# A change to a kernel

A Trainium2 kernel in raw Bass. Each change is traced through the code before it is run; then its result is given, and at the end why.

## The inputs

From the reference program:

~~~python
kernel_name = 'mk_vit_tower_cls_d2_tok_img768_r4_f303fc'
~~~

The reference program's inputs, by name, type and shape:

~~~text
x: float32 [64, 3, 84, 84]
cls_tok: float32 [1, 1, 192]
L0_tok_stem_w: float32 [96, 3, 4, 4]
L0_tok_stem_b: float32 [96]
L0_tok_bn1_g: float32 [96]
L0_tok_bn1_b: float32 [96]
L0_tok_bn1_m: float32 [96]
L0_tok_bn1_v: float32 [96]
L0_tok_off_w: float32 [32, 96, 4, 4]
L0_tok_off_b: float32 [32]
L0_tok_dcn_w: float32 [192, 96, 4, 4]
L0_tok_dcn_b: float32 [192]
L0_tok_bn2_g: float32 [192]
L0_tok_bn2_b: float32 [192]
L0_tok_bn2_m: float32 [192]
L0_tok_bn2_v: float32 [192]
L0_attn_qkv_weight: float32 [576, 192]
L0_attn_proj_weight: float32 [192, 192]
L0_ffn_w1: float32 [768, 192]
L0_ffn_b1: float32 [768]
L0_ffn_alpha_w1: float32 [768]
L0_ffn_alpha_a1: float32 [192]
L0_ffn_w2: float32 [192, 768]
L0_ffn_b2: float32 [192]
L0_ffn_alpha_w2: float32 [192]
L0_ffn_alpha_a2: float32 [768]
L1_attn_qkv_w: float32 [576, 192]
L1_attn_qkv_b: float32 [576]
L1_attn_out_w: float32 [192, 192]
L1_attn_out_b: float32 [192]
L1_attn_rel_pos_emb: float32 [33, 16]
L1_ffn_Ws: float32 [192, 8]
L1_ffn_bs: float32 [8]
L1_ffn_W1: float32 [8, 192, 768]
L1_ffn_b1: float32 [8, 768]
L1_ffn_W2: float32 [8, 768, 192]
L1_ffn_b2: float32 [8, 192]
~~~

## The kernel

This version passes the check below. Parts that the changes do not touch are left out, as marked.

~~~python
import numpy as np
import concourse.bass as bass
from concourse import mybir
from contextlib import ExitStack
F32 = mybir.dt.float32
BF16 = mybir.dt.bfloat16
U32 = mybir.dt.uint32
I32 = mybir.dt.int32
ALU = mybir.AluOpType
ACT = mybir.ActivationFunctionType
AX = mybir.AxisListType
B, CIN, IMG = 64, 3, 84
KP = 4
G1 = IMG // KP
PIX = G1 * G1
G2 = (G1 - KP) // KP + 1
POS = G2 * G2
TOK = POS + 1
TAPS = KP * KP
C1, D = 96, 192
IPT = 4
NT = B // IPT
TT = IPT * TOK
TP = IPT * POS
PK = 111
NK = 4
PIXP = NK * PK
H, DH = 12, 16
KC = 96
FF, FM = 768, 6
E = 8
NREL, MAXREL = 2 * TOK - 1, 16
NS = (B * TOK + E * 127) // 128
EPS = 1e-5
SLOPE = 0.01
MAGIC = 12582912.0
def view(ap, dims, off=0, whole=False):
    return bass.AP(ap.tensor, ap.offset + off, ([] if whole else [list(ap.ap[0])]) + [list(d) for d in dims])
def build(nc, io, out, debug_stage=None):
    ctx = ExitStack()
    with ctx:
        def sb(name, shape, dt=F32, scope=ctx):
            return scope.enter_context(nc.sbuf_tensor(name, shape, dt))
        def sem(name):
            return ctx.enter_context(nc.semaphore(name))
        psum = ctx.enter_context(nc.psum_tensor("psum", [128, 8, 512], F32))
        bank = [psum[:, i, :] for i in range(8)]
        ident = sb("ident", [128, 128])
# ... lines 49 to 71 left out
        zeros = sb("zeros", [128, D])
        tick = sb("tick", [1, 1])
        wr = sb("wr", [KC + 1, 2, E])
        tk = ExitStack()
# ... lines 76 to 78 left out
        posbase = sb("posbase", [TP, 2 * TAPS], scope=tk)
        notcls = sb("notcls", [1, TT], scope=tk)
        clsmat = sb("clsmat", [TT, D], scope=tk)
        wstem = sb("wstem", [49, C1], scope=tk)
        bn1 = sb("bn1", [49, 4, C1], scope=tk)
        inv1 = sb("inv1", [49, C1], scope=tk)
        shift1 = sb("shift1", [1, C1], scope=tk)
        woff = sb("woff", [C1, TAPS, 2 * TAPS], scope=tk)
        wdcn = sb("wdcn", [C1, TAPS, D], scope=tk)
        bn2 = sb("bn2", [C1, 5, D], scope=tk)
        inv2 = sb("inv2", [C1, D], scope=tk)
        bnw = sb("bnw", [C1, D], scope=tk)
        ala2 = sb("ala2", [128, FF], scope=tk)
        ala1 = sb("ala1", [128, D], scope=tk)
        alw2 = sb("alw2", [128, D], scope=tk)
        alw1c = sb("alw1c", [128, FM], scope=tk)
        alw1 = sb("alw1", [KC, FF], scope=tk)
        raw2 = sb("raw2", [128, FM, D], scope=tk)
        raw1 = sb("raw1", [KC, 2, FF], scope=tk)
        shift2 = sb("shift2", [1, D], scope=tk)
        xcol = [sb(f"xcol{u}", [49, IPT, PIXP], scope=tk) for u in range(2)]
        leak = [sb(f"leak{i}", [PK, NK * C1], scope=tk) for i in range(2)]
        hpix = [sb(f"hpix{u}", [PK, IPT, NK, C1], scope=tk) for u in range(2)]
        hch = sb("hch", [C1, TAPS, TP], scope=tk)
        pxy = sb("pxy", [TP, 2 * TAPS], scope=tk)
        dist = sb("dist", [TP, 2 * TAPS, G1], scope=tk)
        tent = sb("tent", [TP, 2 * TAPS, G1], scope=tk)
        wmap = [sb(f"wmap{i}", [TP, PIXP], scope=tk) for i in range(4)]
        wmapT = [sb(f"wmapT{u}", [PK, NK, TAPS, TP], scope=tk) for u in range(2)]
        samp = sb("samp", [C1, TAPS, IPT, TOK], scope=tk)
# ... lines 109 to 184 left out
        par_in = sem("par_in")
        x_in = [sem(f"x_in{u}") for u in range(2)]
        pool_const = sem("pool_const")
        bn_pow = sem("bn_pow")
        fold = sem("fold")
        par_ready = sem("par_ready")
        stem_ready = sem("stem_ready")
        leak_ready = sem("leak_ready")
        hpix_ready = sem("hpix_ready")
        tr_ready = sem("tr_ready")
        tr_evac = sem("tr_evac")
        off_ready = sem("off_ready")
        pxy_ready = sem("pxy_ready")
        dist_ready = sem("dist_ready")
        abs_ready = sem("abs_ready")
        tent_ready = sem("tent_ready")
        wmap_ready = sem("wmap_ready")
        samp_ready = sem("samp_ready")
        samp_evac = sem("samp_evac")
# ... lines 204 to 217 left out
        S = {k: sem(k) for k in names}
# ... lines 219 to 222 left out
        TG = IPT + TAPS
        stem_ps = [bank[2], bank[3]]
        samp_ps = [bank[4], bank[5]]
        off_ps = bank[6][:TP, 0:2 * TAPS]
        dcn_ps = bank[7][:TT, 0:D]
        small = [(ident, "ident"), (iota21, "iota21"), (base, "base"), (off_bias, "off_b"), (notcls, "notcls"),
                 (wstem, "stem_rows"), (woff, "off_w"), (wdcn, "dcn_w")]
        NPAR = len(small) + 2 + IPT
# ... lines 231 to 233 left out
        NW = len(weights)
# ... lines 235 to 237 left out
        NL = len(late) + 2
        NQ = IPT * (TOK * H * NREL)
        scr = nc.dram_tensor("rel_scratch", [NT, NQ], F32).ap()
        xs = nc.dram_tensor("slots_in", [NS * 128, D], F32).ap()
        ys = nc.dram_tensor("slots_out", [NS * 128, D], F32).ap()
        def bcast(name, dst):
            src = io[name]
            if src.shape[0] == 1 and dst.shape[0] > 1:
                n = int(np.prod(src.shape))
                return bass.AP(src.tensor, 0, [[0, dst.shape[0]], [1, n]])
            return src
        FINAL = NT
        block = ctx.enter_context(nc.Block())
        def load_x(eng, t, u):
            eng.dma_start(xcol[u][1:49, :, :], io["xcol"][bass.ds(t, 1), :, :, :]).then_inc(x_in[u], 16)
        @block.sync
        def _(sp):
            load_x(sp, 0, 0)
            for dst, name in small:
                src = io[name]
                if name == "off_b":
                    src = bass.AP(src.tensor, src.offset, [[0, TP], [1, 2 * TAPS]])
                sp.dma_start(dst[:], src).then_inc(par_in, 16)
            sp.dma_start(bn1[:], bass.AP(io["bn1"].tensor, 0, [[0, 49], [1, 4 * C1]])).then_inc(par_in, 16)
            sp.dma_start(bn2[:], bass.AP(io["bn2"].tensor, 0, [[0, C1], [1, 5 * D]])).then_inc(par_in, 16)
            load_x(sp, 1, 1)
            sp.wait_ge(pool_const, 1)
            for i in range(IPT):
                sp.dma_start(clsmat[TOK * i:TOK * i + 1, :], io["cls"]).then_inc(par_in, 16)
            for dst, name in quant:
                sp.dma_start(dst[:], bcast(name, dst)).then_inc(S["quant_in"], 16)
            sp.wait_ge(stem_ready, IPT)
            load_x(sp, 2, 0)
            with sp.Fori(1, NT - 3, 2) as t1:
                for u in (1, 0):
                    t = t1 + (1 - u)
                    sp.wait_ge(stem_ready, IPT * t + IPT)
                    load_x(sp, t + 2, u)
            sp.wait_ge(stem_ready, IPT * (NT - 3) + IPT)
            load_x(sp, NT - 1, 1)
            for dst, name in weights:
                sp.dma_start(dst[:], bcast(name, dst)).then_inc(S["wt_in"], 16)
            sp.wait_ge(S["ms_small"], 2)
            sp.dma_start(xs.rearrange("(j p) d -> p j d", p=128), view(zeros[:], [[0, NS], [1, D]])).then_inc(S["zero_in"], 16)
            sp.wait_ge(h0_ready, NT)
            for dst, name in late:
                sp.dma_start(dst[:], bcast(name, dst)).then_inc(S["attn_par"], 16)
            for u in range(2):
                sp.dma_start(ke[u][:, :, TOK:], io["rel_emb"]).then_inc(S["attn_par"], 16)
            for dst, name in ((w1, "e_w1"), (w2, "e_w2"), (eb2, "e_b2")):
                sp.dma_start(dst[:], io[name]).then_inc(S["moe_in"], 16)
            with sp.Fori(0, NT - 1, 2) as t0:
                for u in range(2):
# ... lines 291 to 294 left out
                for u in range(2):
                    t = t0 + u
                    sp.wait_ge(qr_out[u], 8 * t0 + 16)
                    for i in range(IPT):
                        sp.dma_start(rel[u][TOK * i:TOK * i + TOK, :, :],
                                     view(scr[bass.ds(t, 1), :], [[H * NREL - 1, TOK], [NREL, H], [1, TOK]],
                                          i * TOK * H * NREL + TOK - 1, whole=True)).then_inc(rel_in[u], 16)
            sp.wait_ge(S["scat_done"], 16 * NT)
            for j in range(2):
                sp.dma_start(xg[j][:], xs[128 * j:128 * j + 128, :]).then_inc(xg_in[j], 16)
            with sp.Fori(0, NS - 3, 2) as j0:
                for u in range(2):
                    sp.wait_ge(S["xgT_tr"], j0 + u + 1)
                    sp.dma_start(xg[u][:], xs[bass.ds((j0 + u + 2) * 128, 128), :]).then_inc(xg_in[u], 16)
                for u in range(2):
                    sp.wait_ge(S["y_evac"], j0 + u + 3)
                    sp.dma_start(ys[bass.ds((j0 + u) * 128, 128), :], yo[:, bass.ds(j0 + u, 1), :]).then_inc(y_out[u], 16)
            for u in range(2):
                sp.wait_ge(S["y_evac"], NS + u + 1)
# ... lines 314 to 319 left out
        def _(pool):
            g = nc.gpsimd
            g.memset(clsmat[:], 0.0).then_inc(pool_const, 1)
            g.memset(eps[:], EPS).then_inc(pool_const, 1)
            g.memset(mhalf[:], -0.5).then_inc(pool_const, 1)
            g.memset(samp[:, :, :, 0:1], 0.0).then_inc(pool_const, 1)
            for u in range(2):
                g.memset(xcol[u][0:1, :, :], 1.0).then_inc(pool_const, 1)
            for i in range(4):
                g.memset(wmap[i][:, PIX:PIXP], 0.0).then_inc(pool_const, 1)
            pool.wait_ge(S["quant_dve"], 4)
            c = S["quant_pool"]
            for n, (raw, al, q) in enumerate(((raw1, view(alw1[:], [[0, 2], [1, FF]]), wq1),
                                              (raw2, view(alw2[:], [[0, FM], [1, D]]), wq2))):
                g.tensor_tensor(raw[:], raw[:], al, ALU.mult).then_inc(c, 1)
                pool.wait_ge(c, 4 * n + 1)
                g.tensor_scalar(raw[:], raw[:], -8.0, 7.0, ALU.max, ALU.min).then_inc(c, 1)
                pool.wait_ge(c, 4 * n + 2)
                g.tensor_scalar(raw[:], raw[:], MAGIC, None, ALU.add).then_inc(c, 1)
                pool.wait_ge(c, 4 * n + 3)
                g.tensor_scalar(q[:], raw[:], -MAGIC, None, ALU.add).then_inc(c, 1)
            g.memset(zeros[:], 0.0).then_inc(S["ms_small"], 1)
            g.memset(ones[:], 1.0).then_inc(S["ms_small"], 1)
            pool.wait_ge(S["ms_small"], 2)
            def ln_root(i, t, u, mvt, rst):
                n = i * NT + t + 1
                pool.wait_ge(S["ln_stat"], n)
                g.tensor_tensor(rst[u][:], mvt[u][:, 1:2], eps[:TT, 0:1], ALU.add).then_inc(S["ln_eps"], 1)
                pool.wait_ge(S["ln_eps"], n)
                g.tensor_tensor(rst[u][:], rst[u][:], mhalf[:TT, 0:1], ALU.pow).then_inc(S["ln_rstd"], 1)
# ... lines 350 to 355 left out
            def attention(l):
                with pool.Fori(0, NT - 1, 2) as t0:
                    for u in range(2):
                        ln_root(2 * l, t0 + u, u, mv, rstd)
                    if l == 0:
                        for u in range(2):
                            n = t0 + u + 1
                            pool.wait_ge(S["hv_ready"], n)
                            g.tensor_tensor(hvar[u][:], hvar[u][:], epsdh[:], ALU.add).then_inc(S["hv_eps"], 1)
                            pool.wait_ge(S["hv_eps"], n)
                            g.tensor_tensor(hvar[u][:], hvar[u][:], mhalf[:TT, 0:2 * H], ALU.pow).then_inc(S["hrstd_ready"], 1)
                            pool.wait_ge(S["hrstd_ready"], n)
                            g.tensor_tensor(qmask[u][:], view(hvar[u][:], [[1, 2 * H], [0, IPT]]),
                                            view(maskdh[:], [[0, 2 * H], [1, IPT]]), ALU.mult).then_inc(S["qmask_ready"], 1)
                    for u in range(2):
                        n = l * NT + t0 + u + 1
                        if l == 0:
                            pool.wait_ge(S["qmask_ready"], n)
                        pool.wait_ge(S["cen_ready"], n)
                        m = (bmask if l else qmask[u])
                        g.tensor_tensor(kx[u], view(cen[u][:, H, :], [[DH, H], [0, IPT], [1, DH]]),
                                        view(m[:, H, :], [[IPT, H], [1, IPT], [0, DH]]), ALU.mult).then_inc(S["kx_ready"], 1)
            g.memset(epsdh[:], DH * EPS).then_inc(S["maskdh_ready"], 1)
            g.tensor_scalar(maskdh[:], mask[:], DH ** 0.5, None, ALU.mult).then_inc(S["maskdh_ready"], 1)
            pool.wait_ge(S["maskdh_ready"], 2)
# ... lines 381 to 402 left out
            for t in range(NT):
                g.indirect_dma_start(out=yg[:, t, :], out_offset=None, in_=ys,
                                     in_offset=bass.IndirectOffsetOnAxis(ap=slot[:, t:t + 1], axis=0)).then_inc(S["gath_done"], 16)
        @block.tensor
        def _(pe):
            mm = nc.tensor.matmul
            def front(t, u, first=False):
                pe.wait_ge(x_in[u], 16 if first else 8 * (t - u) + 16)
                for b in range(IPT):
                    if not (first and b < 2):
                        pe.wait_ge(hpix_ready, IPT * t + b - 1)
                    for k in range(NK):
                        m = mm(stem_ps[b % 2][:PK, k * C1:(k + 1) * C1], xcol[u][:, b, k * PK:(k + 1) * PK],
                               wstem[:, :], start=True, stop=True)
                    m.then_inc(stem_ready, 1)
                for b in range(IPT):
                    pe.wait_ge(hpix_ready, IPT * t + b + 1)
                    if not (first and b < 2):
                        pe.wait_ge(tr_evac, TG * t + b - 1)
                    for k in range(NK):
                        m = nc.tensor.transpose(bank[b % 2][:C1, k * PK:(k + 1) * PK], hpix[u][:, b, k, :],
                                                ident[:PK, :PK])
                    m.then_inc(tr_ready, 1)
                pe.wait_ge(tr_evac, TG * t + IPT)
                for k in range(TAPS):
                    m = mm(off_ps, hch[:, k, :], woff[:, k, :], start=(k == 0), stop=(k == TAPS - 1))
                m.then_inc(off_ready, 1)
            def turn_map(t, k):
                pe.wait_ge(wmap_ready, TAPS * t + k + 1)
                pe.wait_ge(tr_evac, TG * t + IPT + k - 1)
                for j in range(NK):
                    m = nc.tensor.transpose(bank[k % 2][:PK, j * TP:(j + 1) * TP],
                                            wmap[k % 4][:, j * PK:(j + 1) * PK], ident[:TP, :TP])
                m.then_inc(tr_ready, 1)
            def back(t, u, nxt):
                pe.wait_ge(tr_evac, TG * t + TG)
                for b in range(IPT):
                    if isinstance(t, int) and t == 0 and b < 2:
                        pass
                    else:
                        pe.wait_ge(samp_evac, IPT * t + b - 1)
                    for k in range(NK):
                        m = mm(samp_ps[b % 2][:C1, 0:TAPS * POS], hpix[u][:, b, k, :],
                               wmapT[u][:, k, :, b * POS:(b + 1) * POS], start=(k == 0), stop=(k == NK - 1))
                        if k == NK - 1:
                            m.then_inc(samp_ready, 1)
                        if nxt:
                            turn_map(t + 1, NK * b + k)
                pe.wait_ge(samp_evac, IPT * t + IPT)
                for k in range(TAPS):
                    mm(dcn_ps, view(samp[:, k, 0, 0:1], [[1, TT]]), wdcn[:, k, :], start=(k == 0), stop=False)
                mm(dcn_ps, notcls[:], shift2[:], start=False, stop=True).then_inc(dcn_ready, 1)
            pe.wait_ge(par_ready, 4)
            pe.wait_ge(pool_const, 10)
            front(0, 0, first=True)
            for k in range(TAPS):
                turn_map(0, k)
            front(1, 1)
            back(0, 0, True)
            with pe.Fori(1, NT - 1, 2) as t:
                for u in (1, 0):
                    front(t + (2 - u), 1 - u)
                    back(t + (1 - u), u, True)
            back(NT - 1, 1, False)
            tr = nc.tensor.transpose
            W = TOK + NREL
            pe.wait_ge(S["wt_in"], 16 * NW)
# ... lines 470 to 583 left out
            with pe.Fori(0, NS - 1, 2) as j0:
# ... lines 585 to 605 left out
                for u in range(2):
                    pe.wait_ge(S["hTa_evac"], j0 + u + 1)
                    pe.wait_ge(S["hTb_evac"], j0 + u + 1)
                    for k in range(FM):
                        mm(bank[4 * u + 1][:, 0:D], hT[u][:, k, :], w2[:, bass.ds(ex[u], 1), k, :], start=(k == 0), stop=False)
                    mm(bank[4 * u + 1][:, 0:D], ones[:], eb2[:, bass.ds(ex[u], 1), :], start=False, stop=True).then_inc(S["y_ready"], 1)
        @block.scalar
        def _(act):
            def front(t, u, first=False):
                for b in range(IPT):
                    act.wait_ge(stem_ready, IPT * t + b + 1)
                    if not (first and b < 2):
                        act.wait_ge(hpix_ready, IPT * t + b - 1)
                    nc.scalar.activation(leak[b % 2][:], stem_ps[b % 2][:PK, 0:NK * C1], ACT.Copy,
                                         scale=SLOPE).then_inc(leak_ready, 1)
                for b in range(IPT):
                    act.wait_ge(tr_ready, TG * t + b + 1)
                    for kh in range(KP):
                        m = nc.scalar.activation(
                            view(hch[:, KP * kh, b * POS:], [[TP, KP], [G2, G2], [1, G2]]),
                            view(bank[b % 2][:C1, kh * G1:], [[1, KP], [KP * G1, G2], [KP, G2]]), ACT.Copy)
                    m.then_inc(tr_evac, 1)
                act.wait_ge(dist_ready, t + 1)
                nc.scalar.activation(dist[:], dist[:], ACT.Abs).then_inc(abs_ready, 1)
                act.wait_ge(abs_ready, t + 1)
                nc.scalar.activation(tent[:], dist[:], ACT.Relu, bias=1.0, scale=-1.0).then_inc(tent_ready, 1)
            def turn_map(t, u, k):
                act.wait_ge(tr_ready, TG * t + IPT + k + 1)
                nc.scalar.activation(wmapT[u][:, :, k, :],
                                     view(bank[k % 2][:PK, 0:1], [[TP, NK], [1, TP]]), ACT.Copy).then_inc(tr_evac, 1)
            def back(t, u, nxt):
                for k in range(TAPS):
                    if nxt:
                        turn_map(t + 1, 1 - u, k)
                act.wait_ge(dcn_ready, t + 1)
                nc.scalar.activation(dleak[:], dcn_ps, ACT.Copy, scale=SLOPE).then_inc(dleak_ready, 1)
            front(0, 0, first=True)
            for k in range(TAPS):
                turn_map(0, 0, k)
            front(1, 1)
            back(0, 0, True)
            with act.Fori(1, NT - 1, 2) as t:
                for u in (1, 0):
                    front(t + (2 - u), 1 - u)
                    back(t + (1 - u), u, True)
            back(NT - 1, 1, False)
            def copy(dst, src):
                return nc.scalar.activation(dst, src, ACT.Copy)
            def attention(l):
                with act.Fori(0, NT - 1, 2) as t0:
                    for u in range(2):
                        act.wait_ge(S["xT_tr"], l * NT + t0 + u + 1)
                        copy(xT[u][0:KC, :, :], bank[4 * u][:KC, 0:2 * TT]).then_inc(S["xT_evac"], 1)
                    for u in range(2):
                        n = l * NT + t0 + u + 1
                        act.wait_ge(S["qkv_ready"], n)
                        if l:
                            copy(cen[u][:], bank[4 * u + 1][:TT, 0:2 * D]).then_inc(S["cen_ready"], 1)
                        copy(vsb[u][:], bank[4 * u + 2][:TT, 0:D]).then_inc(S["v_evac"], 1)
                        if not l:
                            act.wait_ge(S["cen_ready"], n)
                            nc.scalar.activation(view(px[u][:], [[1, 2 * D]]), cen[u][:], ACT.Square).then_inc(S["sq_ready"], 1)
                    for u in range(2):
                        n = l * NT + t0 + u + 1
                        act.wait_ge(S["qT_tr"], n)
                        copy(qT[u][:, 0:3, :], bank[4 * u][:, 0:3 * TT])
                        copy(qT[u][:, 3:6, :], bank[4 * u + 3][:, 0:3 * TT]).then_inc(S["qT_evac"], 1)
                        act.wait_ge(S["kT_ready"], n)
                        copy(ke[u][:, :, 0:TOK], view(bank[4 * u + 2][:, 256:], [[TOK, H // 2], [1, TOK]])).then_inc(S["ke_evac"], 1)
                    if l:
                        for u in range(2):
                            act.wait_ge(S["s_ready"], NT + t0 + u + 1)
                            copy(se[u][:], psum[:TT, 4 * u + 1:4 * u + 3, 0:H // 2 * (TOK + NREL)]).then_inc(S["se_ready"], 1)
                    for u in range(2):
                        act.wait_ge(S["sc_ready"], l * NT + t0 + u + 1)
                        nc.scalar.activation(prob[u][:], sc[u][:], ACT.Exp, scale=DH ** -0.5).then_inc(S["exp_ready"], 1)
                    for u in range(2):
                        act.wait_ge(S["pT_tr"], l * NT + t0 + u + 1)
                        for q in range(3):
                            m = copy(pT[u][:, 4 * q:4 * q + 4, :], bank[4 * u + (0, 3, 1)[q]][:TT, 0:4 * TT])
                        m.then_inc(S["pT_evac"], 1)
                    for u in range(2):
                        act.wait_ge(S["o_ready"], l * NT + t0 + u + 1)
                        copy(osb[u][:], bank[4 * u + 2][:TT, 0:D]).then_inc(S["o_evac"], 1)
                    for u in range(2):
                        act.wait_ge(S["oT_tr"], l * NT + t0 + u + 1)
                        copy(oT[u][0:KC, :, :], bank[4 * u][:KC, 0:2 * TT]).then_inc(S["oT_evac"], 1)
# ... lines 693 to 723 left out
        def _(dve):
            v = nc.vector
            def root(x, y, w, eps_, done, n, each=1):
                def step(ins):
                    nonlocal n
                    ins.then_inc(done, 1)
                    n = n + 1
                    dve.wait_ge(done, n)
                step(v.tensor_scalar(x, x, eps_, None, ALU.add))
                step(v.tensor_scalar(y.bitcast(I32), x.bitcast(I32), -0.5, float(0x5f3759df), ALU.mult, ALU.add))
                for _ in range(3):
                    step(v.scalar_tensor_tensor(w, y, -0.5, y, ALU.mult, ALU.mult))
                    step(v.tensor_tensor(w, w, x, ALU.mult))
                    step(v.scalar_tensor_tensor(y, w, 1.5, y, ALU.add, ALU.mult))
                return n
            dve.wait_ge(par_in, 16 * NPAR)
            n = root(bn1[:, 3, :], inv1[:], bnw[:49, 0:C1], EPS, bn_pow, 0)
            n = root(bn2[:, 3, :], inv2[:], bnw[:], EPS, bn_pow, n)
            v.tensor_tensor(inv1[:], inv1[:], bn1[:, 0, :], ALU.mult).then_inc(bn_pow, 1)
            v.tensor_tensor(inv2[:], inv2[:], bn2[:, 0, :], ALU.mult).then_inc(bn_pow, 1)
            dve.wait_ge(bn_pow, n + 2)
            v.tensor_tensor(wstem[:], wstem[:], inv1[:], ALU.mult).then_inc(fold, 1)
            v.tensor_tensor(wdcn[:], wdcn[:], view(inv2[:], [[0, TAPS], [1, D]]), ALU.mult).then_inc(par_ready, 1)
            v.tensor_tensor(shift1[:], bn1[0:1, 2, :], inv1[0:1, :], ALU.mult).then_inc(fold, 1)
            v.tensor_tensor(shift2[:], bn2[0:1, 4, :], bn2[0:1, 2, :], ALU.subtract).then_inc(fold, 1)
            v.tensor_tensor(posbase[:], base[:], off_bias[:], ALU.add).then_inc(par_ready, 1)
            dve.wait_ge(fold, 3)
            v.tensor_tensor(shift1[:], bn1[0:1, 1, :], shift1[:], ALU.subtract).then_inc(fold, 1)
            v.tensor_tensor(shift2[:], shift2[:], inv2[0:1, :], ALU.mult).then_inc(fold, 1)
            dve.wait_ge(fold, 5)
            v.tensor_tensor(wstem[0:1, :], wstem[0:1, :], shift1[:], ALU.add).then_inc(par_ready, 1)
            v.tensor_tensor(shift2[:], shift2[:], bn2[0:1, 1, :], ALU.add).then_inc(par_ready, 1)
            dve.wait_ge(par_ready, 4)
            dve.wait_ge(pool_const, 10)
            def front(t, u, first=False):
                for b in range(IPT):
                    dve.wait_ge(leak_ready, IPT * t + b + 1)
                    v.tensor_tensor(hpix[u][:, b, :, :], stem_ps[b % 2][:PK, 0:NK * C1], leak[b % 2][:],
                                    ALU.max).then_inc(hpix_ready, 1)
                dve.wait_ge(off_ready, t + 1)
                v.tensor_tensor(pxy[:], off_ps, posbase[:], ALU.add).then_inc(pxy_ready, 1)
                dve.wait_ge(pxy_ready, t + 1)
                v.tensor_tensor(dist[:], view(pxy[:], [[1, 2 * TAPS], [0, G1]]),
                                view(iota21[:], [[0, 2 * TAPS], [1, G1]]), ALU.subtract).then_inc(dist_ready, 1)
                dve.wait_ge(tent_ready, t + 1)
            def make_map(t, k):
                if k >= 4:
                    dve.wait_ge(tr_ready, TG * t + k + 1)
                v.tensor_tensor(view(wmap[k % 4][:], [[G1, G1], [1, G1]]),
                                view(tent[:, k, :], [[1, G1], [0, G1]]),
                                view(tent[:, TAPS + k, :], [[0, G1], [1, G1]]), ALU.mult).then_inc(wmap_ready, 1)
            def back(t, u, nxt):
                for b in range(IPT):
                    if nxt:
                        for k in range(NK):
                            make_map(t + 1, NK * b + k)
                    dve.wait_ge(samp_ready, IPT * t + b + 1)
                    v.tensor_copy(samp[:, :, b, 1:TOK],
                                  view(samp_ps[b % 2][:C1, 0:1], [[POS, TAPS], [1, POS]])).then_inc(samp_evac, 1)
                dve.wait_ge(dleak_ready, t + 1)
                v.tensor_tensor(dmax[:], dcn_ps, dleak[:], ALU.max).then_inc(dmax_ready, 1)
                dve.wait_ge(dmax_ready, t + 1)
                v.tensor_tensor(h[:, bass.ds(t, 1), :], dmax[:], clsmat[:], ALU.add).then_inc(h0_ready, 1)
            q = S["quant_dve"]
            dve.wait_ge(S["quant_in"], 16 * len(quant))
# ... lines 789 to 798 left out
            v.reciprocal(ram[:], am[:]).then_inc(q, 1)
            v.tensor_scalar(s1[:], alw1c[:], am[:, 0:1], None, ALU.mult).then_inc(q, 1)
            v.tensor_copy(identb[:], ident[:]).then_inc(q, 3)
            front(0, 0, first=True)
            for k in range(TAPS):
                make_map(0, k)
            front(1, 1)
            back(0, 0, True)
            with dve.Fori(1, NT - 1, 2) as t:
                for u in (1, 0):
                    front(t + (2 - u), 1 - u)
                    back(t + (1 - u), u, True)
            back(NT - 1, 1, False)
            def mean(t0, i, x_sem, stt, mvt):
                for u in range(2):
                    dve.wait_ge(x_sem, t0 + u + 1 + (NT if i == 3 else 0))
                    v.bn_stats(stt[u][:], h[:, bass.ds(t0 + u, 1), :]).then_inc(S["ln_raw"], 1)
                dve.wait_ge(S["ln_raw"], i * NT + t0 + 2)
                v.memset(tick[:], 0.0)
                for u in range(2):
                    v.bn_aggr(mvt[u][:], stt[u][:]).then_inc(S["ln_stat"], 1)
            def norm(t, i, u, mvt, rst, dst):
                dve.wait_ge(S["ln_rstd"], i * NT + t + 1)
                v.tensor_scalar(dst, h[:, bass.ds(t, 1), :], mvt[u][:, 0:1], rst[u][:, 0:1],
                                ALU.subtract, ALU.mult).then_inc(S["ln_norm"], 1)
            dve.wait_ge(S["attn_par"], 16 * NL)
            dve.wait_ge(S["wt_in"], 16 * NW)
            def attention(l):
                W = TOK + NREL
                with dve.Fori(0, NT - 1, 2) as t0:
# ... lines 829 to 831 left out
                    if l == 0:
                        for u in range(2):
# ... lines 834 to 840 left out
                            v.tensor_tensor(cen[u][:], qk, view(hmean[u][:], [[1, 2 * H], [0, DH]]),
                                            ALU.subtract).then_inc(S["cen_ready"], 1)
                        for u in range(2):
                            dve.wait_ge(S["sq_ready"], t0 + u + 1)
# ... lines 845 to 963 left out
            dve.wait_ge(done, 5)
            v.tensor_tensor(start[:], ends[:], ntile[:], ALU.subtract).then_inc(done, 1)
            dve.wait_ge(done, 6)
            v.tensor_scalar(start[:], start[:], 128.0, None, ALU.mult).then_inc(done, 1)
# ... lines 968 to 984 left out
            with dve.Fori(0, NS - 1, 2) as j0:
# ... lines 986 to 988 left out
                for u in range(2):
                    dve.wait_ge(S["y_ready"], j0 + u + 1)
                    v.tensor_copy(yo[:, bass.ds(j0 + u, 1), :], bank[4 * u + 1][:, 0:D]).then_inc(S["y_evac"], 1)
            dve.wait_ge(S["gath_done"], 16 * NT)
            dve.wait_ge(S["pmax_ready"], NT)
            with dve.Fori(0, NT) as t:
                ht = h[:, bass.ds(t, 1), :]
                v.scalar_tensor_tensor(ht, yg[:, bass.ds(t, 1), :], pmax[:, bass.ds(t, 1)], ht, ALU.mult, ALU.add).then_inc(S["hout"], 1)
def kernel(**a):
    import numpy as np
# ... lines 999 to 1001 left out
    n = {k: np.asarray(v) for k, v in a.items()}
    f = np.float32
    arr = {}
    x = n["x"].reshape(NT, IPT, CIN, G1, KP, G1, KP).transpose(0, 2, 4, 6, 1, 3, 5).reshape(NT, 48, IPT, PIX)
    arr["xcol"] = np.pad(x, ((0, 0), (0, 0), (0, 0), (0, PIXP - PIX)))
    arr["ident"] = np.eye(128, dtype=f)
    arr["iota21"] = np.broadcast_to(np.arange(G1, dtype=f), (TP, G1))
    pos = np.arange(TP) % POS
# ... lines 1010 to 1013 left out
    arr["off_w"] = n["L0_tok_off_w"].reshape(TAPS, 2, C1, TAPS).transpose(2, 3, 1, 0).reshape(C1, TAPS, 2 * TAPS)
    arr["notcls"] = (np.arange(TT) % TOK != 0).astype(f)[None]
    arr["cls"] = n["cls_tok"].reshape(1, D)
    arr["stem_rows"] = np.concatenate([n["L0_tok_stem_b"][None], n["L0_tok_stem_w"].reshape(C1, 48).T], 0)
    arr["bn1"] = np.stack([n["L0_tok_bn1_" + s] for s in "gbmv"])
    arr["bn2"] = np.stack([n["L0_tok_bn2_" + s] for s in "gbmv"] + [n["L0_tok_dcn_b"]])
    arr["dcn_w"] = n["L0_tok_dcn_w"].reshape(D, C1, TAPS).transpose(1, 2, 0)
    def rows(w, b=None):
        wt = w.T.reshape(2, KC, -1).transpose(1, 0, 2)
        last = np.zeros((1, 2, w.shape[0]), f)
        if b is not None:
            last[0, 1] = b
        return np.concatenate([wt, last], 0)
# ... lines 1027 to 1036 left out
    arr["rel_emb"] = np.broadcast_to(np.tile(emb.T, (2 * IPT, 1))[:, None, :], (128, H // 2, NREL))
# ... lines 1038 to 1056 left out
    io, feed = {}, {}
    for k, v in arr.items():
        v = np.ascontiguousarray(v)
        feed[f"in_{k}"] = v
        io[k] = nc.dram_tensor(f"in_{k}", v.shape, mb.dt.from_np(v.dtype), kind="ExternalInput").ap()
    out = nc.dram_tensor("out_0", (B, TOK, D), F32, kind="ExternalOutput").ap()
# ... lines 1063 to 1066 left out
~~~

## The check

Each version is built for the chip and then run in the instruction-level simulator with its race detector on. The run must end, and the outputs must be finite and agree with the reference within bounds. A version can fail by a data race, a semaphore race, a deadlock, NaN or inf, wrong values, a read of memory that it has not written, or a refusal by the build. The simulator fills memory that was never written with NaN and refuses most reads of bytes that still belong to an earlier tile. The race detector takes semaphore waits and drains, with what follows from them, as order. Queue order serves between TensorE's matmuls and transposes, except in the row-tile case below; on another engine it does not order a compute instruction's write after an earlier compute instruction's read, whatever the distance. It also counts as data races, when nothing orders them, two engines on one PSUM bank and 32-partition quadrant, reads included; two matmuls from different row tiles of one tiling mode into one bank and quadrant; and two Pool instructions in which different Q7 cores both read or both write the same 16 partitions, the cores being counted from each operand's start partition. A wait on an engine's compute instruction covers its earlier compute instructions. Most reads of SBUF or PSUM bytes last written under another tensor's name are refused, padding included.

## Change 1, to the kernel above

~~~diff
--- before.py
+++ after.py
@@ -79,15 +79,15 @@
         posbase = sb("posbase", [TP, 2 * TAPS], scope=tk)
         notcls = sb("notcls", [1, TT], scope=tk)
         clsmat = sb("clsmat", [TT, D], scope=tk)
-        wstem = sb("wstem", [49, C1], scope=tk)
-        bn1 = sb("bn1", [49, 4, C1], scope=tk)
-        inv1 = sb("inv1", [49, C1], scope=tk)
-        shift1 = sb("shift1", [1, C1], scope=tk)
+        wstem = sb("wstem", [64 + 49, C1], scope=tk)
+        bn1 = sb("bn1", [64 + 49, 4, C1], scope=tk)
+        inv1 = sb("inv1", [64 + 49, C1], scope=tk)
+        shift1 = sb("shift1", [64 + 49, C1], scope=tk)
         woff = sb("woff", [C1, TAPS, 2 * TAPS], scope=tk)
         wdcn = sb("wdcn", [C1, TAPS, D], scope=tk)
         bn2 = sb("bn2", [C1, 5, D], scope=tk)
         inv2 = sb("inv2", [C1, D], scope=tk)
-        bnw = sb("bnw", [C1, D], scope=tk)
+        bnw = sb("bnw", [128, D], scope=tk)
         ala2 = sb("ala2", [128, FF], scope=tk)
         ala1 = sb("ala1", [128, D], scope=tk)
         alw2 = sb("alw2", [128, D], scope=tk)
@@ -96,10 +96,11 @@
         raw2 = sb("raw2", [128, FM, D], scope=tk)
         raw1 = sb("raw1", [KC, 2, FF], scope=tk)
         shift2 = sb("shift2", [1, D], scope=tk)
-        xcol = [sb(f"xcol{u}", [49, IPT, PIXP], scope=tk) for u in range(2)]
+        xcol = [sb(f"xcol{u}", [64 + 49, IPT // 2, PIXP], scope=tk) for u in range(2)]
         leak = [sb(f"leak{i}", [PK, NK * C1], scope=tk) for i in range(2)]
         hpix = [sb(f"hpix{u}", [PK, IPT, NK, C1], scope=tk) for u in range(2)]
-        hch = sb("hch", [C1, TAPS, TP], scope=tk)
+        hch = sb("hch", [C1, IPT, PIXP], scope=tk)
+        offsb = sb("offsb", [2 * TAPS, TP], scope=tk)
         pxy = sb("pxy", [TP, 2 * TAPS], scope=tk)
         dist = sb("dist", [TP, 2 * TAPS, G1], scope=tk)
         tent = sb("tent", [TP, 2 * TAPS, G1], scope=tk)
@@ -193,7 +194,10 @@
         hpix_ready = sem("hpix_ready")
         tr_ready = sem("tr_ready")
         tr_evac = sem("tr_evac")
+        ones_ready = sem("ones_ready")
         off_ready = sem("off_ready")
+        off_evac = sem("off_evac")
+        offT_ready = sem("offT_ready")
         pxy_ready = sem("pxy_ready")
         dist_ready = sem("dist_ready")
         abs_ready = sem("abs_ready")
@@ -223,7 +227,8 @@
         TG = IPT + TAPS
         stem_ps = [bank[2], bank[3]]
         samp_ps = [bank[4], bank[5]]
-        off_ps = bank[6][:TP, 0:2 * TAPS]
+        off_ps = bank[6][:2 * TAPS, 0:TP]
+        offT_ps = bank[6][:TP, 128:128 + 2 * TAPS]
         dcn_ps = bank[7][:TT, 0:D]
         small = [(ident, "ident"), (iota21, "iota21"), (base, "base"), (off_bias, "off_b"), (notcls, "notcls"),
                  (wstem, "stem_rows"), (woff, "off_w"), (wdcn, "dcn_w")]
@@ -249,7 +254,8 @@
         FINAL = NT
         block = ctx.enter_context(nc.Block())
         def load_x(eng, t, u):
-            eng.dma_start(xcol[u][1:49, :, :], io["xcol"][bass.ds(t, 1), :, :, :]).then_inc(x_in[u], 16)
+            for r in range(2):
+                eng.dma_start(xcol[u][64 * r + 1:64 * r + 49, :, :], io["xcol"][bass.ds(t, 1), r, :, :, :]).then_inc(x_in[u], 16)
         @block.sync
         def _(sp):
             load_x(sp, 0, 0)
@@ -258,7 +264,7 @@
                 if name == "off_b":
                     src = bass.AP(src.tensor, src.offset, [[0, TP], [1, 2 * TAPS]])
                 sp.dma_start(dst[:], src).then_inc(par_in, 16)
-            sp.dma_start(bn1[:], bass.AP(io["bn1"].tensor, 0, [[0, 49], [1, 4 * C1]])).then_inc(par_in, 16)
+            sp.dma_start(bn1[:], bass.AP(io["bn1"].tensor, 0, [[0, 64 + 49], [1, 4 * C1]])).then_inc(par_in, 16)
             sp.dma_start(bn2[:], bass.AP(io["bn2"].tensor, 0, [[0, C1], [1, 5 * D]])).then_inc(par_in, 16)
             load_x(sp, 1, 1)
             sp.wait_ge(pool_const, 1)
@@ -323,8 +329,6 @@
             g.memset(eps[:], EPS).then_inc(pool_const, 1)
             g.memset(mhalf[:], -0.5).then_inc(pool_const, 1)
             g.memset(samp[:, :, :, 0:1], 0.0).then_inc(pool_const, 1)
-            for u in range(2):
-                g.memset(xcol[u][0:1, :, :], 1.0).then_inc(pool_const, 1)
             for i in range(4):
                 g.memset(wmap[i][:, PIX:PIXP], 0.0).then_inc(pool_const, 1)
             pool.wait_ge(S["quant_dve"], 4)
@@ -406,27 +410,34 @@
         @block.tensor
         def _(pe):
             mm = nc.tensor.matmul
-            def front(t, u, first=False):
-                pe.wait_ge(x_in[u], 16 if first else 8 * (t - u) + 16)
-                for b in range(IPT):
-                    if not (first and b < 2):
-                        pe.wait_ge(hpix_ready, IPT * t + b - 1)
-                    for k in range(NK):
-                        m = mm(stem_ps[b % 2][:PK, k * C1:(k + 1) * C1], xcol[u][:, b, k * PK:(k + 1) * PK],
-                               wstem[:, :], start=True, stop=True)
-                    m.then_inc(stem_ready, 1)
-                for b in range(IPT):
-                    pe.wait_ge(hpix_ready, IPT * t + b + 1)
-                    if not (first and b < 2):
-                        pe.wait_ge(tr_evac, TG * t + b - 1)
-                    for k in range(NK):
-                        m = nc.tensor.transpose(bank[b % 2][:C1, k * PK:(k + 1) * PK], hpix[u][:, b, k, :],
-                                                ident[:PK, :PK])
-                    m.then_inc(tr_ready, 1)
+            def stem(t, u, c, first=False):
+                if c == 0:
+                    pe.wait_ge(x_in[u], 32 if first else 16 * (t - u) + 32)
+                if not (first and c == 0):
+                    pe.wait_ge(hpix_ready, IPT * t + 2 * c)
+                for k in range(NK):
+                    for r in range(2):
+                        m = mm(stem_ps[r][:PK, k * C1:(k + 1) * C1], xcol[u][64 * r:64 * r + 49, c, k * PK:(k + 1) * PK],
+                               wstem[64 * r:64 * r + 49, :], start=True, stop=True)
+                        if k == NK - 1:
+                            m.then_inc(stem_ready, 1)
+            def turn_stem(t, u, b, first=False):
+                pe.wait_ge(hpix_ready, IPT * t + b + 1)
+                if not (first and b < 2):
+                    pe.wait_ge(tr_evac, TG * t + b - 1)
+                for k in range(NK):
+                    m = nc.tensor.transpose(bank[b % 2][:C1, k * PK:(k + 1) * PK], hpix[u][:, b, k, :], ident[:PK, :PK])
+                m.then_inc(tr_ready, 1)
+            def offsets(t):
                 pe.wait_ge(tr_evac, TG * t + IPT)
                 for k in range(TAPS):
-                    m = mm(off_ps, hch[:, k, :], woff[:, k, :], start=(k == 0), stop=(k == TAPS - 1))
+                    at = (k // KP) * G1 + k % KP
+                    m = mm(off_ps, woff[:, k, :], view(hch[:, 0, :], [[PIXP, IPT], [KP * G1, G2], [KP, G2]], at),
+                           start=(k == 0), stop=(k == TAPS - 1))
                 m.then_inc(off_ready, 1)
+            def turn_offsets(t):
+                pe.wait_ge(off_evac, t + 1)
+                mm(offT_ps, offsb[:], ident[:2 * TAPS, :2 * TAPS], start=True, stop=True).then_inc(offT_ready, 1)
             def turn_map(t, k):
                 pe.wait_ge(wmap_ready, TAPS * t + k + 1)
                 pe.wait_ge(tr_evac, TG * t + IPT + k - 1)
@@ -434,36 +445,65 @@
                     m = nc.tensor.transpose(bank[k % 2][:PK, j * TP:(j + 1) * TP],
                                             wmap[k % 4][:, j * PK:(j + 1) * PK], ident[:TP, :TP])
                 m.then_inc(tr_ready, 1)
-            def back(t, u, nxt):
+            def sample(t, u, b, k0, k1):
+                if k0 == 0 and not (isinstance(t, int) and t == 0 and b < 2):
+                    pe.wait_ge(samp_evac, IPT * t + b - 1)
+                for k in range(k0, k1):
+                    m = mm(samp_ps[b % 2][:C1, 0:TAPS * POS], hpix[u][:, b, k, :],
+                           wmapT[u][:, k, :, b * POS:(b + 1) * POS], start=(k == 0), stop=(k == NK - 1))
+                if k1 == NK:
+                    m.then_inc(samp_ready, 1)
+            def tile(t, u, nxt):
+                n, un = t + 1, 1 - u
+                if nxt:
+                    stem(n, un, 0)
                 pe.wait_ge(tr_evac, TG * t + TG)
-                for b in range(IPT):
-                    if isinstance(t, int) and t == 0 and b < 2:
-                        pass
-                    else:
-                        pe.wait_ge(samp_evac, IPT * t + b - 1)
-                    for k in range(NK):
-                        m = mm(samp_ps[b % 2][:C1, 0:TAPS * POS], hpix[u][:, b, k, :],
-                               wmapT[u][:, k, :, b * POS:(b + 1) * POS], start=(k == 0), stop=(k == NK - 1))
-                        if k == NK - 1:
-                            m.then_inc(samp_ready, 1)
-                        if nxt:
-                            turn_map(t + 1, NK * b + k)
+                sample(t, u, 0, 0, 2)
+                if nxt:
+                    stem(n, un, 1)
+                sample(t, u, 0, 2, 4)
+                if nxt:
+                    turn_stem(n, un, 0)
+                    turn_stem(n, un, 1)
+                sample(t, u, 1, 0, 2)
+                if nxt:
+                    turn_stem(n, un, 2)
+                    turn_stem(n, un, 3)
+                sample(t, u, 1, 2, 4)
+                if nxt:
+                    offsets(n)
+                sample(t, u, 2, 0, 1)
+                if nxt:
+                    turn_offsets(n)
+                sample(t, u, 2, 1, 4)
+                sample(t, u, 3, 0, 3)
+                if nxt:
+                    turn_map(n, 0)
+                sample(t, u, 3, 3, 4)
+                if nxt:
+                    turn_map(n, 1)
                 pe.wait_ge(samp_evac, IPT * t + IPT)
                 for k in range(TAPS):
                     mm(dcn_ps, view(samp[:, k, 0, 0:1], [[1, TT]]), wdcn[:, k, :], start=(k == 0), stop=False)
+                    if nxt and k < TAPS - 2:
+                        turn_map(n, k + 2)
                 mm(dcn_ps, notcls[:], shift2[:], start=False, stop=True).then_inc(dcn_ready, 1)
             pe.wait_ge(par_ready, 4)
-            pe.wait_ge(pool_const, 10)
-            front(0, 0, first=True)
+            pe.wait_ge(pool_const, 8)
+            pe.wait_ge(ones_ready, 4)
+            stem(0, 0, 0, first=True)
+            stem(0, 0, 1, first=True)
+            for b in range(IPT):
+                turn_stem(0, 0, b, first=True)
+            offsets(0)
+            turn_offsets(0)
             for k in range(TAPS):
                 turn_map(0, k)
-            front(1, 1)
-            back(0, 0, True)
+            tile(0, 0, True)
             with pe.Fori(1, NT - 1, 2) as t:
                 for u in (1, 0):
-                    front(t + (2 - u), 1 - u)
-                    back(t + (1 - u), u, True)
-            back(NT - 1, 1, False)
+                    tile(t + (1 - u), u, True)
+            tile(NT - 1, 1, False)
             tr = nc.tensor.transpose
             W = TOK + NREL
             pe.wait_ge(S["wt_in"], 16 * NW)
@@ -620,11 +660,9 @@
                                          scale=SLOPE).then_inc(leak_ready, 1)
                 for b in range(IPT):
                     act.wait_ge(tr_ready, TG * t + b + 1)
-                    for kh in range(KP):
-                        m = nc.scalar.activation(
-                            view(hch[:, KP * kh, b * POS:], [[TP, KP], [G2, G2], [1, G2]]),
-                            view(bank[b % 2][:C1, kh * G1:], [[1, KP], [KP * G1, G2], [KP, G2]]), ACT.Copy)
-                    m.then_inc(tr_evac, 1)
+                    nc.scalar.activation(hch[:, b, :], bank[b % 2][:C1, 0:PIXP], ACT.Copy).then_inc(tr_evac, 1)
+                act.wait_ge(off_ready, t + 1)
+                nc.scalar.activation(offsb[:], off_ps, ACT.Copy).then_inc(off_evac, 1)
                 act.wait_ge(dist_ready, t + 1)
                 nc.scalar.activation(dist[:], dist[:], ACT.Abs).then_inc(abs_ready, 1)
                 act.wait_ge(abs_ready, t + 1)
@@ -633,22 +671,21 @@
                 act.wait_ge(tr_ready, TG * t + IPT + k + 1)
                 nc.scalar.activation(wmapT[u][:, :, k, :],
                                      view(bank[k % 2][:PK, 0:1], [[TP, NK], [1, TP]]), ACT.Copy).then_inc(tr_evac, 1)
-            def back(t, u, nxt):
-                for k in range(TAPS):
-                    if nxt:
+            def tile(t, u, nxt):
+                if nxt:
+                    front(t + 1, 1 - u)
+                    for k in range(TAPS):
                         turn_map(t + 1, 1 - u, k)
                 act.wait_ge(dcn_ready, t + 1)
                 nc.scalar.activation(dleak[:], dcn_ps, ACT.Copy, scale=SLOPE).then_inc(dleak_ready, 1)
             front(0, 0, first=True)
             for k in range(TAPS):
                 turn_map(0, 0, k)
-            front(1, 1)
-            back(0, 0, True)
+            tile(0, 0, True)
             with act.Fori(1, NT - 1, 2) as t:
                 for u in (1, 0):
-                    front(t + (2 - u), 1 - u)
-                    back(t + (1 - u), u, True)
-            back(NT - 1, 1, False)
+                    tile(t + (1 - u), u, True)
+            tile(NT - 1, 1, False)
             def copy(dst, src):
                 return nc.scalar.activation(dst, src, ACT.Copy)
             def attention(l):
@@ -736,50 +773,67 @@
                     step(v.tensor_tensor(w, w, x, ALU.mult))
                     step(v.scalar_tensor_tensor(y, w, 1.5, y, ALU.add, ALU.mult))
                 return n
+            for u in range(2):
+                for r in range(2):
+                    v.memset(xcol[u][64 * r:64 * r + 1, :, :], 1.0).then_inc(ones_ready, 1)
             dve.wait_ge(par_in, 16 * NPAR)
-            n = root(bn1[:, 3, :], inv1[:], bnw[:49, 0:C1], EPS, bn_pow, 0)
-            n = root(bn2[:, 3, :], inv2[:], bnw[:], EPS, bn_pow, n)
+            n = root(bn1[:, 3, :], inv1[:], bnw[:64 + 49, 0:C1], EPS, bn_pow, 0)
+            n = root(bn2[:, 3, :], inv2[:], bnw[:C1, :], EPS, bn_pow, n)
             v.tensor_tensor(inv1[:], inv1[:], bn1[:, 0, :], ALU.mult).then_inc(bn_pow, 1)
             v.tensor_tensor(inv2[:], inv2[:], bn2[:, 0, :], ALU.mult).then_inc(bn_pow, 1)
             dve.wait_ge(bn_pow, n + 2)
             v.tensor_tensor(wstem[:], wstem[:], inv1[:], ALU.mult).then_inc(fold, 1)
             v.tensor_tensor(wdcn[:], wdcn[:], view(inv2[:], [[0, TAPS], [1, D]]), ALU.mult).then_inc(par_ready, 1)
-            v.tensor_tensor(shift1[:], bn1[0:1, 2, :], inv1[0:1, :], ALU.mult).then_inc(fold, 1)
+            v.tensor_tensor(shift1[:], bn1[:, 2, :], inv1[:], ALU.mult).then_inc(fold, 1)
             v.tensor_tensor(shift2[:], bn2[0:1, 4, :], bn2[0:1, 2, :], ALU.subtract).then_inc(fold, 1)
             v.tensor_tensor(posbase[:], base[:], off_bias[:], ALU.add).then_inc(par_ready, 1)
             dve.wait_ge(fold, 3)
-            v.tensor_tensor(shift1[:], bn1[0:1, 1, :], shift1[:], ALU.subtract).then_inc(fold, 1)
+            v.tensor_tensor(shift1[:], bn1[:, 1, :], shift1[:], ALU.subtract).then_inc(fold, 1)
             v.tensor_tensor(shift2[:], shift2[:], inv2[0:1, :], ALU.mult).then_inc(fold, 1)
             dve.wait_ge(fold, 5)
-            v.tensor_tensor(wstem[0:1, :], wstem[0:1, :], shift1[:], ALU.add).then_inc(par_ready, 1)
+            v.tensor_tensor(wstem[0:1, :], wstem[0:1, :], shift1[0:1, :], ALU.add)
+            v.tensor_tensor(wstem[64:65, :], wstem[64:65, :], shift1[64:65, :], ALU.add).then_inc(par_ready, 1)
             v.tensor_tensor(shift2[:], shift2[:], bn2[0:1, 1, :], ALU.add).then_inc(par_ready, 1)
             dve.wait_ge(par_ready, 4)
-            dve.wait_ge(pool_const, 10)
-            def front(t, u, first=False):
-                for b in range(IPT):
-                    dve.wait_ge(leak_ready, IPT * t + b + 1)
-                    v.tensor_tensor(hpix[u][:, b, :, :], stem_ps[b % 2][:PK, 0:NK * C1], leak[b % 2][:],
-                                    ALU.max).then_inc(hpix_ready, 1)
-                dve.wait_ge(off_ready, t + 1)
-                v.tensor_tensor(pxy[:], off_ps, posbase[:], ALU.add).then_inc(pxy_ready, 1)
+            dve.wait_ge(pool_const, 8)
+            def leaky(t, u, b):
+                dve.wait_ge(leak_ready, IPT * t + b + 1)
+                v.tensor_tensor(hpix[u][:, b, :, :], stem_ps[b % 2][:PK, 0:NK * C1], leak[b % 2][:],
+                                ALU.max).then_inc(hpix_ready, 1)
+            def distances(t):
+                dve.wait_ge(offT_ready, t + 1)
+                v.tensor_tensor(pxy[:], offT_ps, posbase[:], ALU.add).then_inc(pxy_ready, 1)
                 dve.wait_ge(pxy_ready, t + 1)
                 v.tensor_tensor(dist[:], view(pxy[:], [[1, 2 * TAPS], [0, G1]]),
                                 view(iota21[:], [[0, 2 * TAPS], [1, G1]]), ALU.subtract).then_inc(dist_ready, 1)
-                dve.wait_ge(tent_ready, t + 1)
             def make_map(t, k):
                 if k >= 4:
                     dve.wait_ge(tr_ready, TG * t + k + 1)
                 v.tensor_tensor(view(wmap[k % 4][:], [[G1, G1], [1, G1]]),
                                 view(tent[:, k, :], [[1, G1], [0, G1]]),
                                 view(tent[:, TAPS + k, :], [[0, G1], [1, G1]]), ALU.mult).then_inc(wmap_ready, 1)
-            def back(t, u, nxt):
-                for b in range(IPT):
-                    if nxt:
-                        for k in range(NK):
-                            make_map(t + 1, NK * b + k)
-                    dve.wait_ge(samp_ready, IPT * t + b + 1)
-                    v.tensor_copy(samp[:, :, b, 1:TOK],
-                                  view(samp_ps[b % 2][:C1, 0:1], [[POS, TAPS], [1, POS]])).then_inc(samp_evac, 1)
+            def sampled(t, b):
+                dve.wait_ge(samp_ready, IPT * t + b + 1)
+                v.tensor_copy(samp[:, :, b, 1:TOK],
+                              view(samp_ps[b % 2][:C1, 0:1], [[POS, TAPS], [1, POS]])).then_inc(samp_evac, 1)
+            def tile(t, u, nxt):
+                n, un = t + 1, 1 - u
+                if nxt:
+                    for b in range(IPT):
+                        leaky(n, un, b)
+                sampled(t, 0)
+                sampled(t, 1)
+                if nxt:
+                    distances(n)
+                sampled(t, 2)
+                if nxt:
+                    dve.wait_ge(tent_ready, n + 1)
+                    make_map(n, 0)
+                    make_map(n, 1)
+                sampled(t, 3)
+                if nxt:
+                    for k in range(2, TAPS):
+                        make_map(n, k)
                 dve.wait_ge(dleak_ready, t + 1)
                 v.tensor_tensor(dmax[:], dcn_ps, dleak[:], ALU.max).then_inc(dmax_ready, 1)
                 dve.wait_ge(dmax_ready, t + 1)
@@ -799,16 +853,17 @@
             v.reciprocal(ram[:], am[:]).then_inc(q, 1)
             v.tensor_scalar(s1[:], alw1c[:], am[:, 0:1], None, ALU.mult).then_inc(q, 1)
             v.tensor_copy(identb[:], ident[:]).then_inc(q, 3)
-            front(0, 0, first=True)
+            for b in range(IPT):
+                leaky(0, 0, b)
+            distances(0)
+            dve.wait_ge(tent_ready, 1)
             for k in range(TAPS):
                 make_map(0, k)
-            front(1, 1)
-            back(0, 0, True)
+            tile(0, 0, True)
             with dve.Fori(1, NT - 1, 2) as t:
                 for u in (1, 0):
-                    front(t + (2 - u), 1 - u)
-                    back(t + (1 - u), u, True)
-            back(NT - 1, 1, False)
+                    tile(t + (1 - u), u, True)
+            tile(NT - 1, 1, False)
             def mean(t0, i, x_sem, stt, mvt):
                 for u in range(2):
                     dve.wait_ge(x_sem, t0 + u + 1 + (NT if i == 3 else 0))
@@ -1002,8 +1057,9 @@
     n = {k: np.asarray(v) for k, v in a.items()}
     f = np.float32
     arr = {}
-    x = n["x"].reshape(NT, IPT, CIN, G1, KP, G1, KP).transpose(0, 2, 4, 6, 1, 3, 5).reshape(NT, 48, IPT, PIX)
-    arr["xcol"] = np.pad(x, ((0, 0), (0, 0), (0, 0), (0, PIXP - PIX)))
+    x = n["x"].reshape(NT, IPT, CIN, G1, KP, G1, KP).transpose(0, 2, 4, 6, 1, 3, 5)
+    x = x.reshape(NT, 48, IPT // 2, 2, PIX).transpose(0, 3, 1, 2, 4)
+    arr["xcol"] = np.pad(x, ((0, 0), (0, 0), (0, 0), (0, 0), (0, PIXP - PIX)))
     arr["ident"] = np.eye(128, dtype=f)
     arr["iota21"] = np.broadcast_to(np.arange(G1, dtype=f), (TP, G1))
     pos = np.arange(TP) % POS
@@ -1014,7 +1070,8 @@
     arr["off_w"] = n["L0_tok_off_w"].reshape(TAPS, 2, C1, TAPS).transpose(2, 3, 1, 0).reshape(C1, TAPS, 2 * TAPS)
     arr["notcls"] = (np.arange(TT) % TOK != 0).astype(f)[None]
     arr["cls"] = n["cls_tok"].reshape(1, D)
-    arr["stem_rows"] = np.concatenate([n["L0_tok_stem_b"][None], n["L0_tok_stem_w"].reshape(C1, 48).T], 0)
+    stem = np.concatenate([n["L0_tok_stem_b"][None], n["L0_tok_stem_w"].reshape(C1, 48).T], 0)
+    arr["stem_rows"] = np.concatenate([stem, np.zeros((15, C1), f), stem], 0)
     arr["bn1"] = np.stack([n["L0_tok_bn1_" + s] for s in "gbmv"])
     arr["bn2"] = np.stack([n["L0_tok_bn2_" + s] for s in "gbmv"] + [n["L0_tok_dcn_b"]])
     arr["dcn_w"] = n["L0_tok_dcn_w"].reshape(D, C1, TAPS).transpose(1, 2, 0)
~~~

### Trace

1. Inventory, in diff order.
 - SBUF: `wstem`, `bn1`, `inv1`, `shift1` grow to 113 partitions and `bnw` to 128. `xcol` becomes [113, 2, 444], `hch` [96, 4, 444], and `offsb` [32, 100] is new.
 - Semaphores: `ones_ready`, `off_evac`, `offT_ready` are new.
 - PSUM: bank 6 now holds `off_ps` [32, 0:100] and `offT_ps` [100, 128:160].
 - SP: `load_x` issues two DMAs, and `bn1` is broadcast to 113 rows.
 - Pool: two `xcol` memsets go, so `pool_const` totals 8.
 - PE: `stem`, `turn_stem`, `offsets`, `turn_offsets`, `sample`, `tile` replace `front` and `back`.
 - ACT: one `hch` copy per image, and `offsb`.
 - DVE: ones memsets, wider folds, a new order of work.
 - Host: `xcol` and `stem_rows` are relaid.

2. Constants: G2=5, POS=25, TP=100, TOK=26, TT=104, PIX=441, PIXP=444, NT=16, TG=20. `xcol` falls from 7104 to 3552 bytes per partition each; `hch` rises from 6400 to 7104; `offsb` adds 400. The net is a reduction. Tensors declared before `xcol` keep their per-partition size.

3. Does image b reach the right half? The host reshapes to (48, 2, 2, PIX) and transposes to (NT, 2, 48, 2, PIX), so b = 2c + r. `stem` puts half r, slot c into `stem_ps[r]`, and ACT reads `stem_ps[b % 2]`. These match. `stem_rows` has 49+15+49 = 113 rows. Partitions 49..63 of `xcol` are unwritten, but the slices are 0:49 and 64:113; rows 0 and 64 come from DVE memsets, with `ones_ready` at 4 awaited by PE.

4. Are the `x_in` counts right? Each load gives 32. Tile 0 waits 32; tile 1 (u=1) waits 16·0+32 = 32; tile 2 waits 64; tile 15 waits 16·14+32 = 256 after eight loads. The reload for t+2 follows `stem_ready` 4t+4, reached by the last matmul of tile t, so two loads of one buffer never mix in one count.

5. Row tiles: K=49 at partitions 0 and 64, with both operands at the same start. The halves write banks 2 and 3, never a shared bank. Can `stem_ready` 4t+1 be met by r=1's increment? r=0's k=3 matmul is issued first, and the Trainium skill (TensorE) states that matmuls end in program order even when tiles overlap. ACT then reads bank 2 while PE may finish bank 3.

6. Bank release: `stem(n,0)` waits `hpix_ready` 4n and `stem(n,1)` waits 4n+2. DVE's max comes after `leak_ready`, so both readers of banks 2 and 3 are finished. At the start, c=1 waits 2.

7. Folding: `bn1` rows are all loaded and `bnw[:113, 0:96]` fits. `fold` counts 3, then 5; `par_ready` counts wdcn, posbase, wstem row 64, shift2 = 4. The `wstem[0:1]` add has no increment. It is directly before the row-64 add on DVE, whose increment PE awaits, and a wait on an engine's compute instruction covers its earlier compute instructions. The row-64 inputs both start at partition 64, so the two-quadrant hang does not arise.

8. `pool_const`: clsmat, eps, mhalf, samp, four wmaps = 8. PE and DVE wait 8.

9. `offsets`: the view index is 444b + 84i + 4j + 21kh + kw; the former gather read kh·21 + kw + 84i + 4j. Equal. All 444 columns of each image are written by four 111-column transposes and copied. The moving operand has three free dims of 4·5·5 = 100, matching N; stationary [96, 32] gives [32, 100]. `turn_offsets` yields [100, 32] through the identity, in the former layout.

10. Bank 6 and start flags: the offsets group closes at k=15; ACT waits `off_ready`, writes `offsb` and increments `off_evac`; PE waits for it before writing `offT_ps`; DVE waits `offT_ready`. Could the next tile's `offsets` collide with DVE's read? It follows `hpix_ready` of that tile, whose leaky ops come after `distances` of the previous tile on DVE. The read is covered. `offsb` is rewritten only after the next `off_ready`, later than `turn_offsets` on PE.

11. `hch` reuse: ACT waited `off_ready` of the previous tile before copying again. For `turn_stem(n,0)`, `tr_evac` 20n−1 is exactly map 14's copy out of bank 0; b=1 waits 20n, map 15.

12. Deadlock trial, t=1, n=2. PE `stem(2,0)` needs hpix 8, done in the previous tile. `stem(2,1)` needs 10, from DVE leaky 0 and 1, which need only ACT. DVE then does leaky 2 and 3, sampled 0 and 1, `distances`. PE gives `samp_ready` 6 before `offsets`; image 2's first matmul needs `samp_evac` 5, already produced. `turn_offsets` needs only ACT. `samp_ready` 7 comes next; image 3 needs `samp_evac` 6, which DVE makes before `distances`. `turn_map(2,0)` needs wmap 33, made after sampled 2 and the tent. DVE sampled 3 needs `samp_ready` 8, issued after that map. `make_map` 4 needs `tr_ready` 45, which is map 0; map 15 needs 56, map 11. PE turns maps 2..15 between the dcn taps. No cycle. The last tile drops all next-tile work consistently.

13. Reuse in the new order.
 - `wmap[0..3]` of n overwrite maps 12..15 of t: `sample(t)` follows `tr_evac` 20t+20, and DVE holds `samp_ready` first.
 - `hpix[un]` follows `samp_ready` of t−1.
 - `wmapT[un]` follows `dcn_ready` of t−1 on ACT.
 - `dist` follows `tent_ready`, which also orders the rewrite of `pxy` after DVE's own read.
 - `samp` follows `dleak_ready` of t−1.
 - `tent`'s rewrite follows `dist_ready`, later on DVE than the earlier maps.
 - `dmax`'s rewrite follows `hpix_ready` or `samp_evac` through PE and ACT; the latter serves tile 15.

14. Interleaved accumulation: sample groups occupy bank 4 or 5, dcn bank 7, transposes banks 0 and 1, stems 2 and 3. No start flag hits an open group.

15. The attention lines are partly left out; the change does not edit them. No fault was found in the printed parts. The riskiest new access is the stem pair on two row tiles, closed by separate banks and `hpix_ready` 4t+2c; bank 6's double use is next, closed by `off_evac` and `offT_ready`. The forecast is a pass, the remaining doubt being how the checker treats increments across row tiles.

Verdict before the run: it passes the check (chance of passing: 86 in 100).

### Result

The version passed the check.

## Why change 1 passed

A near version failed with a data race:

~~~text
RaceCondition: Serialization hazard (Pool instruction with Q7 core 4 writing SBUF partitions 64-79 then Pool instruction with Q7 core 0 writing SBUF partitions 64-79): the earlier instruction is Pool instruction #8 and engine Pool is only synchronized with Pool instructions through #4 when the current instruction issues; two Q7 cores both reading, or both writing, the same 16 SBUF partitions at the same time can corrupt data and hang the Pool engine (seen on trn2 hardware). Make the Pool engine wait for the earlier instruction's completion before it issues the current one.
Earlier instruction:
[cut]
~~~

From that version to this one:

~~~diff
--- before.py
+++ after.py
@@ -195,4 +195,5 @@
         tr_ready = sem("tr_ready")
         tr_evac = sem("tr_evac")
+        ones_ready = sem("ones_ready")
         off_ready = sem("off_ready")
         off_evac = sem("off_evac")
@@ -329,7 +330,4 @@
             g.memset(mhalf[:], -0.5).then_inc(pool_const, 1)
             g.memset(samp[:, :, :, 0:1], 0.0).then_inc(pool_const, 1)
-            for u in range(2):
-                g.memset(xcol[u][0:1, :, :], 1.0).then_inc(pool_const, 1)
-                g.memset(xcol[u][64:65, :, :], 1.0).then_inc(pool_const, 1)
             for i in range(4):
                 g.memset(wmap[i][:, PIX:PIXP], 0.0).then_inc(pool_const, 1)
@@ -492,5 +490,6 @@
                 mm(dcn_ps, notcls[:], shift2[:], start=False, stop=True).then_inc(dcn_ready, 1)
             pe.wait_ge(par_ready, 4)
-            pe.wait_ge(pool_const, 12)
+            pe.wait_ge(pool_const, 8)
+            pe.wait_ge(ones_ready, 4)
             stem(0, 0, 0, first=True)
             stem(0, 0, 1, first=True)
@@ -775,4 +774,7 @@
                     step(v.scalar_tensor_tensor(y, w, 1.5, y, ALU.add, ALU.mult))
                 return n
+            for u in range(2):
+                for r in range(2):
+                    v.memset(xcol[u][64 * r:64 * r + 1, :, :], 1.0).then_inc(ones_ready, 1)
             dve.wait_ge(par_in, 16 * NPAR)
             n = root(bn1[:, 3, :], inv1[:], bnw[:64 + 49, 0:C1], EPS, bn_pow, 0)
@@ -794,5 +796,5 @@
             v.tensor_tensor(shift2[:], shift2[:], bn2[0:1, 1, :], ALU.add).then_inc(par_ready, 1)
             dve.wait_ge(par_ready, 4)
-            dve.wait_ge(pool_const, 12)
+            dve.wait_ge(pool_const, 8)
             def leaky(t, u, b):
                 dve.wait_ge(leak_ready, IPT * t + b + 1)
~~~

The easiest break was at the ones rows of the split `xcol`, at partitions 0 and 64. The near version wrote both on Pool, the second with `g.memset(xcol[u][64:65, :, :], 1.0)`. By the task's rule and the message, Q7 cores are counted from the operand's start, so that one-partition write uses core 0 for partitions 64-79.

An earlier Pool memset starting at partition 0 and reaching past 64 uses core 4 there; `clsmat` (104 partitions) and `samp` (96) both do. The message's instruction #8 is likely the `samp` memset, just before the `xcol` pair. No Pool wait stands between, so core 4 and core 0 may write the same 16 partitions at once. The bytes need not overlap.

Here those Pool memsets are gone. The remaining printed opening memsets, of `clsmat`, `eps`, `mhalf`, `samp` and `wmap`, all start at partition 0, so each core keeps its own 16 partitions. DVE writes the rows with `v.memset(xcol[u][64 * r:64 * r + 1, :, :], 1.0).then_inc(ones_ready, 1)`, 2 × 2 = 4 increments, and PE runs `pe.wait_ge(ones_ready, 4)` before its first stem matmul. The DMAs fill only rows 1..48 and 65..112.

On a chip. No chip run of this version is shown, and a pass in the simulator leaves that open.

The trace in hindsight. The forecast was right. Step 3 came nearest the deciding point: rows 0 and 64 come from DVE memsets, "with `ones_ready` at 4 awaited by PE". That closes the missing-write risk.

Step 8 only counted `pool_const` to 8 and did not ask which Q7 cores write which partitions, so the reason for moving the memsets off Pool was not reached. Step 15 ranked the stem pair and bank 6 as riskiest instead.

The result settles step 5's and step 15's doubt for this checker: the paired row tiles in banks 2 and 3, with their `stem_ready` increments, are accepted. The left-out lines of attention and `kernel` were not needed for the deciding point.

To carry over. When a change moves an operand to a nonzero start partition, check which engine writes it: on Pool, count Q7 cores from that start and compare them with unwaited neighbouring Pool instructions over the same 16 partitions.
